# A change to a kernel

A Trainium2 kernel in Tile for eight cores. Each change is traced through the code before it is run; then its result is given, and at the end why.

## The inputs

From the reference program:

~~~python
kernel_name = 'mk_adaln_d1_jaxref_r4_48d38d'
~~~

The reference program's inputs, by name, type and shape, before any split over the cores:

~~~text
L0_attn_x: bfloat16 [4, 1024, 256]
L0_attn_w_qkv: bfloat16 [768, 256]
L0_attn_b_qkv: bfloat16 [768]
L0_attn_w_o: bfloat16 [256, 256]
L0_attn_b_o: bfloat16 [256]
L0_ffn_gate_weight: bfloat16 [32, 256]
L0_ffn_e_score_correction_bias: bfloat16 [32]
L0_ffn_experts_gate_up: bfloat16 [32, 256, 256]
L0_ffn_experts_down: bfloat16 [32, 256, 128]
L0_ffn_shared_gate_w: bfloat16 [256, 256]
L0_ffn_shared_up_w: bfloat16 [256, 256]
L0_ffn_shared_down_w: bfloat16 [256, 256]
L0_c: bfloat16 [4, 256]
L0_wmod: bfloat16 [256, 1536]
~~~

## The kernel

This version passes the check below. Parts that the changes do not touch are left out, as marked.

~~~python
import concourse.tile as tile
from concourse import mybir, bass
AF = mybir.ActivationFunctionType
ALU = mybir.AluOpType
AX = mybir.AxisListType
BF = mybir.dt.bfloat16
F16 = mybir.dt.float16
F32 = mybir.dt.float32
F32R = mybir.dt.float32r
DEN_LO = 1e3
DEN_HI = 2.5e30
B8 = ("core_a", "core_b", "hbm")
def input_shard_spec():
    return {
        "L0_attn_x": (("core_a", "core_b"), None, None),
        "L0_attn_w_qkv": ("hbm", None),
        "L0_attn_b_qkv": ("hbm",),
        "L0_c": (("core_a", "core_b"), None),
    }
def kernel(tc, ins, outs):
    nc = tc.nc
    x_d = ins["L0_attn_x"]
    with (
        tc.sbuf_pool(name="cst", bufs=1) as cst,
        tc.sbuf_pool(name="wrk", bufs=2) as wrk,
        tc.psum_pool(name="psS", bufs=2) as psS,
        tc.psum_pool(name="psG", bufs=3) as psG,
        tc.psum_pool(name="psO", bufs=1) as psO,
        tc.tile_pool(name="drm", bufs=2, space=bass.MemoryType.DRAM) as drm,
    ):
        x_sb = wrk.tile([128, 8, 256], BF, name="x_sb", tag="xs", bufs=1)
# ... lines 32 to 34 left out
        c_col = cst.tile([128, 2], BF, name="c_col")
        nc.scalar.dma_start(out=c_col[:], in_=ins["L0_c"][0].rearrange("(k p) -> p k", p=128))
        wmod = cst.tile([128, 2, 1536], BF, name="wmod")
        wmv = ins["L0_wmod"][:].rearrange("(k p) n -> p k n", p=128)
        nc.sync.dma_start(out=wmod[:, :, 0:512], in_=wmv[:, :, 0:512])
        wqT = cst.tile([128, 2, 384], BF, name="wqT")
        nc.sync.dma_start_transpose(wqT[:], ins["L0_attn_w_qkv"][:])
        b_all = cst.tile([128, 384], BF, name="b_all")
        nc.gpsimd.dma_start(out=b_all[:], in_=ins["L0_attn_b_qkv"][:].rearrange("(o n) -> o n", o=1).broadcast_to([128, 384]))
        nc.sync.dma_start(out=wmod[:, :, 512:1536], in_=wmv[:, :, 512:1536])
        bo_b = cst.tile([128, 256], BF, name="bo_b")
        nc.gpsimd.dma_start(out=bo_b[:], in_=ins["L0_attn_b_o"][:].rearrange("(o n) -> o n", o=1).broadcast_to([128, 256]))
        eb_b = cst.tile([128, 32], BF, name="eb_b")
        nc.gpsimd.dma_start(out=eb_b[:], in_=ins["L0_ffn_e_score_correction_bias"][:].rearrange("(o n) -> o n", o=1).broadcast_to([128, 32]))
        xo = cst.tile([128, 4, 256], BF, name="xo")
        pid = nc.gpsimd.partition_id()
        nc.gpsimd.dma_start(out=xo[:], in_=x_d[0, bass.ds((pid % 2) * 512, 512), :].rearrange("(k p) d -> p k d", p=128))
        woT = cst.tile([128, 2, 256], BF, name="woT")
        nc.sync.dma_start_transpose(woT[:], ins["L0_attn_w_o"][:])
        gtT = cst.tile([128, 2, 32], BF, name="gtT")
        nc.sync.dma_start_transpose(gtT[:], ins["L0_ffn_gate_weight"][:])
        guT = cst.tile([128, 2, 34 * 256], BF, name="guT")
        dnT = cst.tile([128, 34 * 256], BF, name="dnT")
# ... lines 58 to 66 left out
        ones = cst.tile([128, 512], BF, name="ones")
        idf = cst.tile([128, 128], F32, name="idf")
        wq = cst.tile([128, 2, 8, 32], F32R, name="wq")
        wk = cst.tile([128, 2, 8, 32], F32R, name="wk")
        wv = cst.tile([128, 2, 8, 16], BF, name="wv")
        E = cst.tile([128, 128], BF, name="E")
        onesf = cst.tile([128, 1], F32, name="onesf")
        eps = cst.tile([128, 1], F32, name="eps")
        tiny = cst.tile([128, 1], F32, name="tiny")
        mhalf = cst.tile([128, 1], F32, name="mhalf")
        OY = psO.tile([128, 512], F32, name="OY")
        Ov = OY[:, 0:136].rearrange("p (h r d) -> p h r d", h=2, r=4)
        Yv = OY[:, 256:512]
        br2 = cst.tile([1, 2, 8, 32], BF, name="br2")
        V = cst.tile([128, 8, 8, 17], F16, name="V")
        idb = cst.tile([128, 128], BF, name="idb")
        nidx = cst.tile([128, 32], F32, name="nidx")
        ec = cst.tile([128, 2], F32, name="ec")
        sc2 = cst.tile([128, 2, 2], BF, name="sc2")
        mcol = cst.tile([128, 8], F32, name="mcol")
        bcol = cst.tile([128, 5], F32, name="bcol")
        rmask = cst.tile([128, 1], F32, name="rmask")
        st = cst.tile([128, 8, 6], F32, name="st")
        mv = cst.tile([128, 8, 2], F32, name="mv")
        rstd = cst.tile([128, 8], F32, name="rstd")
        nmr = cst.tile([128, 8], F32, name="nmr")
        z = wrk.tile([128, 8, 256], F32, name="z", tag="big")
        E0 = wrk.tile([128, 4096], F32R, name="E0", tag="ev", bufs=1)
        hT = E0[:, 0:2048].rearrange("p (k n) -> p k n", k=2)
        early = [E0[:, 2048 + 512 * i:2560 + 512 * i].bitcast(F32) for i in range(4)]
        KT = cst.tile([128, 2, 1024], F32R, name="KT")
        QT = cst.tile([128, 2, 1024], F32R, name="QT")
        hq = hT.rearrange("p k (s b a) -> p k a b s", b=2, a=8)
        kmh0 = cst.tile([128, 2, 2], F32, name="kmh0")
        kmh1 = cst.tile([128, 2, 2], F32, name="kmh1")
        hT16 = wrk.tile([128, 2, 1024], F16, name="hT16", tag="big")
        def warm(n):
            wm = psG.tile([128, 512], F32, name="wm", tag="gu")
            for _ in range(n):
                nc.tensor.matmul(wm[:], lhsT=ones[:, 0:128], rhs=ones[:], start=True, stop=True)
        def mod_cols(g):
            pm = psG.tile([128, 512], F32, name="pm", tag="gu")
            for n in range(4):
                blk = 6 * g + n
                for k in range(2):
                    nc.tensor.matmul(pm[:, 2 * n:2 * n + 2], lhsT=wmod[:, k, blk * 128:(blk + 1) * 128], rhs=sc2[:, k, :], start=(k == 0), stop=(k == 1))
            yield
            mtmp = wrk.tile([128, 8], F32, name="mtmp")
            nc.vector.tensor_copy(mtmp[:], pm[:, :8])
            mt = mtmp[:].rearrange("p (n t) -> p n t", t=2)
            nc.vector.tensor_tensor(mcol[:, 4 * g:4 * g + 4], mt[:, :, 0], mt[:, :, 1], op=ALU.add)
            nc.vector.tensor_scalar(mcol[:, 4 * g + 2:4 * g + 4], mcol[:, 4 * g + 2:4 * g + 4], 1.0, None, op0=ALU.add)
        def bn(t):
            nc.vector.bn_stats(st[:, t, :], x_sb[:, t, :])
        def aggr(hf):
            for t in range(4 * hf, 4 * hf + 4):
                nc.vector.bn_aggr(mv[:, t, :], st[:, t, :])
            h4 = slice(4 * hf, 4 * hf + 4)
            nc.scalar.activation(rstd[:, h4], mv[:, h4, 1], AF.Ln, bias=eps[:])
            nc.scalar.activation(rstd[:, h4], rstd[:, h4], AF.Exp, scale=-0.5)
        def set_nmr(hf):
            h4 = slice(4 * hf, 4 * hf + 4)
            nc.vector.scalar_tensor_tensor(nmr[:, h4], in0=mv[:, h4, 0], scalar=-1.0, in1=rstd[:, h4], op0=ALU.mult, op1=ALU.mult)
        def set_z(t, eng):
            if eng == "a":
                nc.scalar.activation(z[:, t, :], x_sb[:, t, :], AF.Identity, scale=rstd[:, t:t + 1], bias=nmr[:, t:t + 1])
            else:
                nc.vector.tensor_scalar(z[:, t, :], x_sb[:, t, :], rstd[:, t:t + 1], nmr[:, t:t + 1], op0=ALU.mult, op1=ALU.add)
        def tr_z(hf):
            pz = psS.tile([128, 2, 512], F32, name="pz", tag="S")
            for i in range(4):
                for k in range(2):
                    nc.tensor.transpose(pz[:, k, i * 128:(i + 1) * 128], z[:, 4 * hf + i, k * 128:(k + 1) * 128], idf[:])
            return pz
        def set_hT(hf, pz):
            sl = slice(hf * 512, hf * 512 + 512)
            nc.scalar.activation(hT[:, 0, sl], pz[:, 0, :], AF.Identity, scale=mcol[:, 2:3], bias=mcol[:, 0:1])
            nc.vector.tensor_scalar(hT[:, 1, sl], pz[:, 1, :], mcol[:, 3:4], mcol[:, 1:2], op0=ALU.mult, op1=ALU.add)
            nc.gpsimd.tensor_copy(hT16[:, :, sl], hT[:, :, sl])
        def key_range(kmh):
            km = wrk.tile([128, 2], F32, name="km")
            nc.vector.tensor_tensor(km[:, 0:1], kmh[:, 0, 0:1], kmh[:, 0, 1:2], op=ALU.max)
            nc.vector.tensor_tensor(km[:, 1:2], kmh[:, 1, 0:1], kmh[:, 1, 1:2], op=ALU.min)
            nc.vector.tensor_tensor(km[:], km[:], km[:], op=ALU.mult)
            Ek = wrk.tile([128, 2, 128], BF, name="Ek")
            for i in range(2):
                nc.vector.tensor_scalar(Ek[:, i, :], E[:], km[:, i:i + 1], km[:, i:i + 1], op0=ALU.mult, op1=ALU.mult)
            return Ek
        def mm_k(qd, hf):
            pk = psG.tile([128, 512], F32, name="pk", tag="gu")
            for k in range(2):
                nc.tensor.matmul(pk[:], lhsT=wk[:, k, qd * 4:qd * 4 + 4, :], rhs=hT[:, k, hf * 512:hf * 512 + 512], start=(k == 0), stop=(k == 1))
            return pk
        def mm_q(qd, hf):
            pq = psG.tile([128, 512], F32, name="pq", tag="gu")
            for r2 in range(2):
                o = pq[:].rearrange("p (a b s) -> p a b s", a=4, b=2)[:, :, r2, :]
                for k in range(2):
                    nc.tensor.matmul(o, lhsT=wq[:, k, qd * 4:qd * 4 + 4, :], rhs=hq[:, k, hf * 4:hf * 4 + 4, r2, :], start=(k == 0), stop=(k == 1))
            return pq
        def q_act(hf, pq):
            q_sb, q2 = early[hf], early[2 + hf]
            nc.scalar.activation(q_sb, pq[:], AF.Identity, bias=bcol[:, 0:1])
            nc.scalar.activation(q2, q_sb, AF.Square)
            q4 = wrk.tile([128, 3, 512], BF, name="q4")
            nc.scalar.activation(q4[:, 2, :], q2, AF.Square)
            return q_sb, q4
        def q_split(q_sb, q4):
            nc.vector.scalar_tensor_tensor(q4[:, 0, :], in0=q_sb, scalar=0.0, in1=q4[:, 2, :], op0=ALU.is_gt, op1=ALU.mult)
            nc.gpsimd.tensor_tensor(q4[:, 1, :], q4[:, 2, :], q4[:, 0, :], op=ALU.subtract)
        def calc_c(hf, q4, Ek):
            pc = psG.tile([128, 512], F32, name="pc", tag="gu")
            for i in range(2):
                nc.tensor.matmul(pc[:], lhsT=Ek[:, i, :], rhs=q4[:, i, :], start=(i == 0), stop=(i == 1))
            c1 = early[2 + hf]
            nc.scalar.activation(c1, pc[:], AF.Ln, bias=tiny[:])
            nc.scalar.activation(c1, c1, AF.Exp, scale=0.25)
            return c1
        def set_QT(qd, hf, c1, q_sb):
            nc.vector.scalar_tensor_tensor(QT[:, qd, hf * 512:hf * 512 + 512], in0=c1, scalar=rmask[:], in1=q_sb, op0=ALU.mult, op1=ALU.add)
        def mm_v(g):
            pv = psG.tile([128, 4, 8, 16], F32, name="pv", tag="gu")
            for i in range(4):
                t = 4 * g + i
                for k in range(2):
                    nc.tensor.matmul(pv[:, i], lhsT=hT16[:, k, t * 128:(t + 1) * 128], rhs=wv[:, k, :, :], start=(k == 0), stop=(k == 1))
            return pv
        bva = b_all[:].rearrange("p (h c) -> p h c", c=48)
        bv4 = bva[:, :, 32:48].rearrange("p (o h) c -> p o h c", o=1).broadcast_to([128, 4, 8, 16])
        def set_V(g, pv):
            nc.vector.tensor_tensor(V[:, 4 * g:4 * g + 4, :, 0:16], pv[:], bv4, op=ALU.add)
        wqv = wqT[:].rearrange("p k (h c) -> p k h c", c=48)
        brv = b_all[0:1].rearrange("o (h c) -> o h c", c=48)
        with tc.manual_schedule(engines={mybir.EngineType.PE, mybir.EngineType.Activation, mybir.EngineType.DVE}):
# ... lines 201 to 250 left out
            pb = psG.tile([128, 512], F32, name="pb", tag="gu")
# ... lines 252 to 270 left out
            for hf in range(2):
                sl = slice(hf * 512, hf * 512 + 512)
                nc.vector.tensor_reduce(kmh0[:, 0, hf:hf + 1], KT[:, 0, sl], axis=AX.X, op=ALU.max)
                nc.vector.tensor_reduce(kmh0[:, 1, hf:hf + 1], KT[:, 0, sl], axis=AX.X, op=ALU.min)
                if hf == 0:
                    pq1 = mm_q(0, 1)
# ... lines 277 to 288 left out
            c1 = calc_c(1, q1[1], Ek0)
            set_QT(0, 1, c1, q1[0])
        nc.gpsimd.tensor_copy(idb[:], idf[:])
        nc.gpsimd.iota(nidx[:], pattern=[[-1, 32]], base=0, channel_multiplier=0, allow_small_or_imprecise_dtypes=True)
        nc.gpsimd.tensor_scalar(nidx[:], nidx[:], 1e-30, 0.0, op0=ALU.mult, op1=ALU.add)
        KTs = cst.tile([128, 2, 1024], F32R, name="KTs")
        QTs = cst.tile([128, 2, 1024], F32R, name="QTs")
        def prep():
# ... lines 297 to 299 left out
            for _ in mc:
                pass
            gtr = cst.tile([128, 2, 32], F32R, name="gtr")
            nc.gpsimd.tensor_copy(gtr[:], gtT[:])
            scb = wrk.tile([128, 2, 2, 128], BF, name="scb", bufs=1)
# ... lines 305 to 309 left out
            for n, off in ((0, 512), (1, 1280)):
                pg = psG.tile([128, 512], F32, name="pg", tag="gu")
                for k in range(2):
                    for j in range(2):
                        nc.tensor.matmul(pg[:, :256], lhsT=scb[:, k, j, :], rhs=wmod[:, k, off:off + 256], start=(k + j == 0), stop=(k + j == 2))
                yield
                gr = wrk.tile([128, 256], F32, name="gr", bufs=1)
                nc.vector.tensor_copy(gr[:], pg[:, :256])
                sg = wrk.tile([128, 256], F32, name="sg", bufs=1)
                nc.vector.tensor_scalar(sg[:], gr[:], 0.0, 2.0, op0=ALU.is_ge, op1=ALU.mult)
                ab = wrk.tile([128, 256], F32, name="ab", bufs=1)
# ... lines 321 to 323 left out
                gt = cst.tile([128, 256], F32, name=f"g{n}")
# ... lines 325 to 327 left out
            wo2 = cst.tile([128, 2, 256], F32R, name="wo2")
            for k in range(2):
                nc.gpsimd.tensor_tensor(wo2[:, k, :], woT[:, k, :], gab[0][:], op=ALU.mult)
            gabo = wrk.tile([128, 256], F32, name="gabo", bufs=1)
# ... lines 332 to 335 left out
        def prep_q1():
# ... lines 337 to 346 left out
            for hf in range(2):
# ... lines 348 to 353 left out
                q4 = wrk.tile([128, 3, 512], BF, name="q4")
# ... lines 355 to 369 left out
        def swap(qd):
            for T, Ts in ((KT, KTs), (QT, QTs)):
                for g in range(2):
                    nc.sync.dma_start(out=Ts[64 * g:64 * g + 64, qd, :].bitcast(F32), in_=T[64 - 64 * g:128 - 64 * g, qd, :].bitcast(F32))
        sml = {}
        xb = cst.tile([128, 4, 256], F32, name="xb")
        mine = cst.tile([128, 4, 256], BF, name="mine")
        den = cst.tile([128, 4, 2, 8], F32, name="den")
        x1s = cst.tile([128, 4, 256], F32, name="x1s")
        def out_proj(p, a):
            pa = psG.tile([128, 512], F32, name="pa", tag="gu")
            for h in range(2):
                nc.tensor.transpose(pa[:, h * 128:(h + 1) * 128], a[:, h].rearrange("p r d -> p (r d)"), idf[:])
            aT = wrk.tile([128, 2, 2, 64], F32R, name="aT")
            nc.vector.tensor_copy(aT[:].rearrange("p b h s -> p h b s"), pa[:, :256].rearrange("p (h b s) -> p h b s", h=2, b=2))
            po = psG.tile([128, 512], F32, name="po", tag="gu")
            for r2 in range(2):
                nc.tensor.matmul(po[:, :256], lhsT=aT[:, r2].rearrange("p h s -> p (h s)"), rhs=sml["wo2"][:, r2, :], start=(r2 == 0), stop=(r2 == 1))
            nc.vector.tensor_tensor(x1s[:, p, :], po[:, :256], xb[:, p, :], op=ALU.add)
        def S_emit(u):
            p, hf = u // 8, u // 4 % 2
            qd = p // 2
            S = [psS.tile([128, 1024], F32, name="S", tag="S") for _ in range(2)]
            Ps = []
            sl = slice(hf * 512, hf * 512 + 512)
            for g in range(2):
                t = 2 * (u % 4) + g
                for h in range(2):
                    if p == 0 or g == 0:
                        b, K, Q = 64 * (p % 2) + 32 * h, KT, QT
                    else:
                        b, K, Q = 64 * (1 - p % 2) + 32 * h, KTs, QTs
                    nc.tensor.matmul(S[g][:, h * 512:h * 512 + 512], lhsT=K[b:b + 32, qd, t * 128:(t + 1) * 128], rhs=Q[b:b + 32, qd, sl], start=True, stop=True)
            for g in range(2):
                P = wrk.tile([128, 2, 512], BF, name="P", bufs=4)
                nc.scalar.activation(P[:].rearrange("p a b -> p (a b)"), S[g][:], AF.Exp)
                Ps.append(P)
            return Ps
        def AV_emit(u, Ps):
            p = u // 8
            for g in range(2):
                t = 2 * (u % 4) + g
                for h in range(2):
                    for r in range(4):
                        nc.tensor.matmul(Ov[:, h, r, :], lhsT=Ps[g][:, h, r * 128:(r + 1) * 128], rhs=V[:, t, 2 * p + h, :],
                                         start=False, stop=(t == 7), skip_group_check=True)
        avals = {}
        def half_end(p, hf):
            if hf == 0:
                avals[p] = wrk.tile([128, 2, 8, 16], F32, name="a")
            a = avals[p]
            oc = wrk.tile([128, 2, 4, 17], F32, name="oc")
            nc.vector.tensor_copy(oc[:], Ov)
            nc.vector.memset(OY[:, 0:136], 0.0)
            nc.gpsimd.tensor_copy(den[:, p, hf, :].rearrange("p (h r) -> p h r", h=2), oc[:, :, :, 16])
            rec = wrk.tile([128, 2, 4], F32, name="rec")
            nc.vector.reciprocal(rec[:], oc[:, :, :, 16])
            for h in range(2):
                nc.vector.tensor_tensor(a[:, h, 4 * hf:4 * hf + 4, :], oc[:, h, :, 0:16],
                                        rec[:, h].rearrange("p (r o) -> p r o", o=1).broadcast_to([128, 4, 16]), op=ALU.mult)
        chunk = {}
        def chain(p, redo=False):
            a = avals[p]
            yield "S"
            pa = psG.tile([128, 512], F32, name="pa", tag="gu")
            for h in range(2):
                nc.tensor.transpose(pa[:, h * 128:(h + 1) * 128], a[:, h].rearrange("p r d -> p (r d)"), idf[:])
            yield "W"
            aT = wrk.tile([128, 2, 2, 64], F32R, name="aT")
            nc.vector.tensor_copy(aT[:].rearrange("p b h s -> p h b s"), pa[:, :256].rearrange("p (h b s) -> p h b s", h=2, b=2))
            yield "S"
            x1 = x1s[:, p, :]
            po = psG.tile([128, 512], F32, name="po", tag="gu")
            for r2 in range(2):
                nc.tensor.matmul(po[:, :256], lhsT=aT[:, r2].rearrange("p h s -> p (h s)"), rhs=sml["wo2"][:, r2, :], start=(r2 == 0), stop=(r2 == 1))
            yield "W"
            nc.vector.tensor_tensor(x1, po[:, :256], xb[:, p, :], op=ALU.add)
            yield
            s6 = wrk.tile([128, 6], F32, name="s6")
            nc.vector.bn_stats(s6[:], x1)
            yield
            m2 = wrk.tile([128, 2], F32, name="m2")
            nc.vector.bn_aggr(m2[:], s6[:])
            yield
            ve = wrk.tile([128, 1], F32, name="ve")
            nc.vector.tensor_scalar(ve[:], m2[:, 1:2], 1e-5, None, op0=ALU.add)
            rs = wrk.tile([128, 1], F32, name="rs")
            nc.gpsimd.tensor_tensor(rs[:], ve[:], mhalf[:], op=ALU.pow)
            yield "W"
            z2 = wrk.tile([128, 256], F32, name="z2")
            nc.vector.tensor_scalar(z2[:], x1, m2[:, 0:1], rs[:], op0=ALU.subtract, op1=ALU.mult)
            yield "S"
            pz2 = psG.tile([128, 512], F32, name="pz2", tag="gu")
            h2r = wrk.tile([128, 2, 128], F32R, name="h2r")
            h2 = chunk[p]["h2"] if redo and p not in done else wrk.tile([128, 2, 128], BF, name="h2")
            for k in range(2):
                nc.tensor.transpose(pz2[:, k * 128:(k + 1) * 128], z2[:, k * 128:(k + 1) * 128], idf[:])
            yield "W"
            for k in range(2):
                nc.vector.tensor_scalar(h2r[:, k, :], pz2[:, k * 128:(k + 1) * 128], mcol[:, 6 + k:7 + k], mcol[:, 4 + k:5 + k], op0=ALU.mult, op1=ALU.add)
            nc.gpsimd.tensor_copy(h2[:], h2r[:])
            if not redo:
                chunk[p] = dict(h2=h2)
            chunk[p]["h2"] = h2
            yield "S"
            pr = psG.tile([128, 512], F32, name="pr", tag="gu")
            for k in range(2):
                nc.tensor.matmul(pr[:, :32], lhsT=h2r[:, k, :], rhs=sml["gtr"][:, k, :], start=(k == 0), stop=(k == 1))
            sc = wrk.tile([128, 32], F32, name="sc")
            nc.scalar.activation(sc[:], pr[:, :32], AF.Exp, scale=-1.0)
            if not redo:
                queue.extend((p, n) for n in range(17))
            yield "S"
            nc.vector.tensor_scalar(sc[:], sc[:], 1.0, None, op0=ALU.add)
            yield
            nc.vector.reciprocal(sc[:], sc[:])
            yield
            sf = wrk.tile([128, 32], F32, name="sf")
            nc.vector.tensor_tensor(sf[:], sc[:], eb_b[:], op=ALU.add)
            yield
            gs = wrk.tile([128, 8], F32, name="gs")
            nc.vector.tensor_reduce(gs[:], sf[:].rearrange("p (g e) -> p g e", e=4), axis=AX.X, op=ALU.max)
            yield
            m8 = wrk.tile([128, 8], F32, name="m8")
            nc.vector.max(m8[:], gs[:])
            yield
            gm = wrk.tile([128, 8], F32, name="gm")
            nc.vector.tensor_scalar(gm[:], gs[:], m8[:, 3:4], None, op0=ALU.is_ge)
            yield
            nc.vector.tensor_tensor(sf[:].rearrange("p (g e) -> p g e", e=4), sf[:].rearrange("p (g e) -> p g e", e=4),
# ... lines 500 to 503 left out
            m8b = wrk.tile([128, 8], F32, name="m8b")
            nc.vector.max(m8b[:], sf[:])
            yield
            wsum = wrk.tile([128, 1], F32, name="wsum")
            w = wrk.tile([128, 32], F32, name="w")
            nc.vector.scalar_tensor_tensor(w[:], in0=sf[:], scalar=m8b[:, 5:6], in1=sc[:], op0=ALU.is_ge, op1=ALU.mult, accum_out=wsum[:])
            yield
            nc.vector.tensor_scalar(wsum[:], wsum[:], 1e-20, None, op0=ALU.add)
            yield
            nc.vector.reciprocal(wsum[:], wsum[:])
            yield
            cmb = wrk.tile([128, 32], BF, name="cmb")
            nc.vector.tensor_scalar(cmb[:], w[:], wsum[:], 1.25, op0=ALU.mult, op1=ALU.mult)
            yield "S"
            pt = psG.tile([128, 1024], BF, name="pt", tag="gu")
            nc.tensor.transpose(pt[:32, :128], cmb[:], idb[:])
            yield "W"
            cT = wrk.tile([32, 128], BF, name="cT")
            nc.vector.tensor_copy(cT[:], pt[:32, :128])
            cb = cbs[p % 2]
            if p < 3 or redo:
                cd = drm.tile([32, 128], BF, name="cd")
                nc.sync.dma_start(out=cd[:], in_=cT[:])
                for g in range(2):
                    nc.sync.dma_start(out=cb[:, 16 * g:16 * g + 16, :], in_=cd[16 * g:16 * g + 16, :].rearrange("(o e) t -> o e t", o=1).broadcast_to([128, 16, 128]))
                if not redo:
                    timers.append([p, 6.5])
            else:
                yield "S"
                for g in range(8):
                    pcb = psG.tile([128, 4, 128], F32, name="pcb", tag="gu")
                    for e in range(4):
                        nc.tensor.matmul(pcb[:, e, :], lhsT=idb[0:32, 4 * g + e:4 * g + e + 1].broadcast_to([32, 128]), rhs=cT[:], start=True, stop=True)
                    nc.scalar.activation(cb[:, 4 * g:4 * g + 4, :], pcb[:], AF.Identity)
                    if g == 3:
                        yield "S"
            if p == 3 and not redo:
                chunk[p]["cb"] = cb
        cbs = [wrk.tile([128, 32, 128], BF, name=f"cb{i}", tag="big") for i in range(2)]
        queue = []
        half = []
        pend = []
        chains = []
        stuck = [None]
        timers = []
        def drip(n=1):
            for _ in range(n):
                if not chains or stuck[0] == "S":
                    return
                stuck[0] = next(chains[0], "E")
                if stuck[0] == "E":
                    chains.pop(0)
                    stuck[0] = None
        def hop():
            if stuck[0] == "S":
                stuck[0] = None
                drip()
        def pair(p, n):
            j = ([16] + list(range(16)))[n]
            h2 = chunk[p]["h2"]
            G = psG.tile([128, 2, 2, 128], F32, name="G", tag="gu")
# ... lines 565 to 569 left out
            th = wrk.tile([128, 256], BF, name="th", bufs=3)
            g2 = G[:, 0].rearrange("p e t -> p (e t)")
            nc.scalar.activation(th[:], g2, AF.Tanh, scale=0.5)
            w1 = wrk.tile([128, 256], BF, name="w1", bufs=3)
            nc.vector.scalar_tensor_tensor(w1[:], in0=th[:], scalar=1.0, in1=g2, op0=ALU.add, op1=ALU.mult)
            half.append((p, n, j, G, w1))
        def second():
            p, n, j, G, w1 = half.pop(0)
            u2 = G[:, 1].rearrange("p e t -> p (e t)")
            w2 = wrk.tile([128, 256], BF, name="w2", bufs=12)
            nc.vector.tensor_tensor(w2[:], w1[:], u2, op=ALU.mult)
            hand(p, n, j, w2[:])
        def hand(p, n, j, w2):
            hc = wrk.tile([128, 256], BF, name="hc", bufs=6)
            if j < 16:
                cb = cbs[p % 2]
                weigh.append(lambda: nc.gpsimd.tensor_tensor(hc[:], w2, cb[:, 2 * j:2 * j + 2, :].rearrange("p e t -> p (e t)"), op=ALU.mult))
            else:
                weigh.append(lambda: nc.gpsimd.tensor_scalar(hc[:], w2, 0.5, 0.0, op0=ALU.mult, op1=ALU.add))
            pend.append([p, n, j, hc, 0, w2])
        weigh = []
        def weights(most=2):
            k = 0
            for q in pend:
                if q[4] == 0 and weigh and (q[1] == 0 or "cb" in chunk[q[0]]) and k < most:
                    weigh.pop(0)()
                    q[4] = 1
                    k += 1
                elif q[4] == 0:
                    break
                else:
                    q[4] += 1
        def down():
            p, n, j, hc, _, _ = pend.pop(0)
            for e in range(2):
                nc.tensor.matmul(Yv, lhsT=hc[:, e * 128:(e + 1) * 128], rhs=dnT[:, (2 * j + e) * 256:(2 * j + e + 1) * 256], start=False, stop=(n == 16 and e == 1), skip_group_check=True)
            if n == 16:
                finish(p)
        def finish(p):
            yg = wrk.tile([128, 256], F32, name="yg")
            nc.vector.tensor_tensor(yg[:], Yv, sml["gb"][:], op=ALU.mult)
            if p < 3:
                nc.vector.memset(Yv, 0.0)
            nc.gpsimd.tensor_tensor(mine[:, p, :], yg[:], x1s[:, p, :], op=ALU.add)
            done.add(p)
        done = set()
        def check_den():
            ok = wrk.tile([128, 64], F32, name="ok", bufs=1)
            dv = den[:].rearrange("p a b c -> p (a b c)")
            nc.vector.tensor_scalar(ok[:], dv, DEN_LO, None, op0=ALU.is_ge)
            cnt = wrk.tile([128, 1], F32, name="cnt", bufs=1)
            nc.vector.scalar_tensor_tensor(ok[:], in0=dv, scalar=DEN_HI, in1=ok[:], op0=ALU.is_le, op1=ALU.mult, accum_out=cnt[:])
            yield
            pn = psG.tile([128, 512], F32, name="pn", tag="gu")
            nc.tensor.matmul(pn[0:1, 0:1], lhsT=cnt[:], rhs=onesf[:], start=True, stop=True)
            yield
            nc.vector.tensor_scalar(bad[:], pn[0:1, 0:1], -1.0, 8192.0, op0=ALU.mult, op1=ALU.add)
        bad = cst.tile([1, 1], mybir.dt.int32, name="bad")
        a_all = E0[:, 0:1024].bitcast(F32)
        def exact_attention():
            dq = drm.tile([2, 256, 1024], F32, name="dq", bufs=1)
            for i, T in enumerate((QT, KT)):
                nc.sync.dma_start(out=dq[i].rearrange("(q p) n -> p q n", p=128), in_=T[:].bitcast(F32))
            qk = E0[0:16, 1024:3072].rearrange("p (i n) -> p i n", i=2)
            Vx = wrk.tile([128, 8, 17], F16, name="Vx", tag="th", bufs=3)
            with tc.For_i(0, 8, 1) as ph:
                nc.sync.dma_start(out=qk.bitcast(F32), in_=dq[:, bass.ds(ph * 32, 16), :].rearrange("i p n -> p i n"))
                nc.gpsimd.tensor_copy(Vx[:], V[:, :, bass.ds(ph, 1), :].rearrange("p t o d -> p t (o d)"))
                with tc.For_i(0, 8, 1) as r:
                    S = psS.tile([128, 1024], F32, name="Sx", tag="S")
                    qx = E0[0:16, 3072:3200]
                    nc.vector.tensor_copy(qx, qk[:, 0, bass.ds(r * 128, 128)])
                    for n in range(2):
                        nc.tensor.matmul(S[:, n * 512:n * 512 + 512], lhsT=qx, rhs=qk[:, 1, n * 512:n * 512 + 512], start=True, stop=True)
                    mx = wrk.tile([128, 1], F32, name="mx", tag="wsum")
                    nc.vector.tensor_reduce(mx[:], S[:], axis=AX.X, op=ALU.max)
                    nc.vector.tensor_scalar(mx[:], mx[:], -1.0, None, op0=ALU.mult)
                    P = wrk.tile([128, 1024], BF, name="Px", tag="P", bufs=4)
                    nc.scalar.activation(P[:], S[:], AF.Exp, bias=mx[:])
                    pT = psG.tile([128, 1024], BF, name="pT", tag="gu")
                    for t in range(8):
                        nc.tensor.transpose(pT[:, t * 128:(t + 1) * 128], P[:, t * 128:(t + 1) * 128], idb[:])
                    PT = wrk.tile([128, 1024], BF, name="PTx", tag="P", bufs=4)
                    nc.vector.tensor_copy(PT[:], pT[:])
                    po = psG.tile([128, 512], F32, name="pox", tag="gu")
                    for t in range(8):
                        nc.tensor.matmul(po[:, 0:17], lhsT=PT[:, t * 128:(t + 1) * 128], rhs=Vx[:, t, :], start=(t == 0), stop=(t == 7))
                    rx = wrk.tile([128, 1], F32, name="rx", tag="wsum")
                    nc.vector.reciprocal(rx[:], po[:, 16:17])
                    nc.vector.tensor_scalar(a_all[:, bass.ds(ph * 128 + r * 16, 16)], po[:, 0:16], rx[:], None, op0=ALU.mult)
        def again(p, j, shared, w2=None, hc=None):
            h2 = chunk[p]["h2"]
            G = psG.tile([128, 2, 2, 128], F32, name="G", tag="gu")
            for gu in range(2):
                for e in range(2):
                    for k in range(2):
                        nc.tensor.matmul(G[:, gu, e, :], lhsT=guT[:, k, bass.ds(j * 512 + e * 256 + gu * 128, 128)], rhs=h2[:, k, :], start=(k == 0), stop=(k == 1))
            tw = wrk.tile([128, 2, 512], BF, name="tw", tag="P", bufs=4)
            th, w1 = tw[:, 0, 0:256], tw[:, 1, 0:256]
            g2, u2 = (G[:, i].rearrange("p e t -> p (e t)") for i in range(2))
            nc.scalar.activation(th, g2, AF.Tanh, scale=0.5)
            nc.vector.scalar_tensor_tensor(w1, in0=th, scalar=1.0, in1=g2, op0=ALU.add, op1=ALU.mult)
            w2 = tw[:, 0, 256:512] if w2 is None else w2
            nc.vector.tensor_tensor(w2, w1, u2, op=ALU.mult)
            if hc is False:
                return
            hc = tw[:, 1, 256:512] if hc is None else hc
            if shared:
                nc.gpsimd.tensor_scalar(hc, w2, 0.5, 0.0, op0=ALU.mult, op1=ALU.add)
            else:
                nc.gpsimd.tensor_tensor(hc, w2, cbs[p % 2][:, bass.ds(j * 2, 2), :].rearrange("p e t -> p (e t)"), op=ALU.mult)
            return hc
        def again_down(j, hc):
            for e in range(2):
                nc.tensor.matmul(Yv, lhsT=hc[:, e * 128:(e + 1) * 128], rhs=dnT[:, bass.ds(j * 512 + e * 256, 256)], start=False, stop=False, skip_group_check=True)
        def redo():
            assert not half and not chains
            nc.vector.memset(Yv, 0.0)
            exact_attention()
            for p in range(4):
                avals[p] = a_all[:, 256 * p:256 * p + 256].rearrange("p (h r d) -> p h r d", h=2, r=8)
                for _ in chain(p, True):
                    pass
                waiting = {v[1] for v in pend + queue if v[0] == p}
                downed = min(waiting) if waiting else 17
                if downed:
                    assert p == min(set(range(4)) - done) or p in done
                    again_down(16, again(p, 16, True))
                    with tc.For_i(0, downed - 1, 1) as j:
                        again_down(j, again(p, j, False))
                for v in pend:
                    if v[0] == p:
                        again(p, (v[1] - 1) % 17, v[1] == 0, v[5], v[3][:] if v[4] else False)
                if p in done:
                    finish(p)
        def downs(most, age=4):
            for _ in range(most):
                if pend and pend[0][4] >= age and pend[0][1] < 16:
                    down()
        def last_down():
            if pend and pend[0][4] >= 3 and pend[0][1] == 16:
                down()
                return True
        def moe_step(dt):
            for t in timers:
                t[1] -= dt
            while timers and timers[0][1] <= 0:
                p, _ = timers.pop(0)
                chunk[p]["cb"] = True
            if queue and len(pend) + len(half) < 12 and all("cb" in chunk[q] for q in {v[0] for v in pend + half} - {queue[0][0]}):
                pair(*queue.pop(0))
            if len(half) > 1 or (half and not queue):
                second()
            weights()
        def quad_step():
            for t in timers:
                t[1] -= 1.6
            while timers and timers[0][1] <= 0:
                p, _ = timers.pop(0)
                chunk[p]["cb"] = True
            if queue and len(weigh) < 6 and len(pend) < 11 and all("cb" in chunk[q] for q in {v[0] for v in pend} - {queue[0][0]}):
                take = [queue.pop(0)]
                if take[0][1] > 0 and queue and queue[0][0] == take[0][0]:
                    take.append(queue.pop(0))
                p = take[0][0]
                h2 = chunk[p]["h2"]
                js = [([16] + list(range(16)))[n] for _, n in take]
                ex = [2 * j + e for j in js for e in range(2)]
                w = 128 * len(ex)
                G = psS.tile([128, 2, 512], F32, name="G4", tag="S")
                for gu in range(2):
                    for i, e in enumerate(ex):
                        for k in range(2):
                            o = e * 256 + gu * 128
                            nc.tensor.matmul(G[:, gu, i * 128:(i + 1) * 128], lhsT=guT[:, k, o:o + 128], rhs=h2[:, k, :], start=(k == 0), stop=(k == 1))
                tw = wrk.tile([128, 2, 512], BF, name="tw", tag="P", bufs=4)
                th, w1 = tw[:, 0], tw[:, 1]
                nc.scalar.activation(th[:, :w], G[:, 0, :w], AF.Tanh, scale=0.5)
                nc.vector.scalar_tensor_tensor(w1[:, :w], in0=th[:, :w], scalar=1.0, in1=G[:, 0, :w], op0=ALU.add, op1=ALU.mult)
                drip(1)
                w2 = wide[len(wide_used) % 4]
                wide_used.append(0)
                nc.vector.tensor_tensor(w2[:, :w], w1[:, :w], G[:, 1, :w], op=ALU.mult)
                for (_, n), j in zip(take, js):
                    i = 256 * take.index((p, n))
                    hand(p, n, j, w2[:, i:i + 256])
            weights(4)
        pr0 = prep()
        pr1 = prep_q1()
        swap(0)
        with tc.manual_schedule(engines={mybir.EngineType.PE, mybir.EngineType.Activation, mybir.EngineType.DVE}):
            Ps = {0: S_emit(0)}
            for u in range(32):
# ... lines 763 to 765 left out
                if end:
                    moe_step(1.3)
                    moe_step(1.3)
                drip(2)
                AV_emit(u, Ps.pop(u))
                if u < 15:
                    for _ in range(2):
                        next(pr1, None)
                if u % 4 == 3:
                    half_end(u // 8, u // 4 % 2)
                hop()
                drip(5)
                if not end:
                    moe_step(1.3)
                    moe_step(1.3)
                downs(3)
                if u < 7:
                    next(pr0, None)
                    next(pr0, None)
                if u % 8 == 7:
                    chains.append(chain(u // 8))
                hop()
            while half:
                second()
            wt = wrk.tile([128, 4, 512], BF, name="wt", tag="xs", bufs=1)
            wide = [wt[:, i] for i in range(4)]
            wide_used = []
            test = check_den()
            def tail():
                last_down()
                drip(6)
                quad_step()
                downs(4, 3)
                hop()
            while chains:
                tail()
                next(test, None)
            for _ in test:
                pass
        flag = nc.values_load(bad[0:1, 0:1], min_val=0, max_val=8192)
        with tc.If(flag > 0):
            redo()
        with tc.manual_schedule(engines={mybir.EngineType.PE, mybir.EngineType.Activation, mybir.EngineType.DVE}):
            while queue or pend:
                tail()
        every = wrk.tile([128, 4, 8, 256], BF, name="every", tag="ev", bufs=1)
        ov = outs[0][:].rearrange("b s d -> (b s) d").rearrange("(r k p) f -> p k r f", r=8, k=4)
        with tc.collective(replica_groups=[list(range(8))], shared_outs=[every[:]], sems=4) as cc:
            for k in range(4):
                cc.remote_dma_broadcast_einops(every[:, k], mine[:, k], remote_sem=cc.sems[k], repeat="R p f -> S p R f")
            for k in range(4):
                cc.wait_inc(cc.sems[k], 16, acquire=[every[:, k]])
# ... lines 818 to 820 left out
~~~

## The check

Each version is built for the chip and then run in the instruction-level simulator with its race detector on. The run must end, and the outputs must be finite and agree with the reference within bounds. A version can fail by a data race, a semaphore race, a deadlock, NaN or inf, wrong values, a read of memory that it has not written, or a refusal by the build. The simulator fills memory that was never written with NaN and refuses most reads of bytes that still belong to an earlier tile. Tile gives a tile its slot at its first write; tiles of one tag take their slots in the order in which the code first writes them, while other ready work may be reordered; a deadlock over slots is found when the kernel is built.

## Change 1, to the kernel above

~~~diff
--- before.py
+++ after.py
@@ -1,3 +1,4 @@
+import math
 import concourse.tile as tile
 from concourse import mybir, bass
 AF = mybir.ActivationFunctionType
@@ -7,7 +8,7 @@
 F16 = mybir.dt.float16
 F32 = mybir.dt.float32
 F32R = mybir.dt.float32r
-DEN_LO = 1e3
+DEN_LO = 8.7e-27
 DEN_HI = 2.5e30
 B8 = ("core_a", "core_b", "hbm")
 def input_shard_spec():
@@ -80,6 +81,7 @@
         br2 = cst.tile([1, 2, 8, 32], BF, name="br2")
         V = cst.tile([128, 8, 8, 17], F16, name="V")
         idb = cst.tile([128, 128], BF, name="idb")
+        etile = cst.tile([128, 32], F32, name="etile")
         nidx = cst.tile([128, 32], F32, name="nidx")
         ec = cst.tile([128, 2], F32, name="ec")
         sc2 = cst.tile([128, 2, 2], BF, name="sc2")
@@ -289,6 +291,7 @@
             c1 = calc_c(1, q1[1], Ek0)
             set_QT(0, 1, c1, q1[0])
         nc.gpsimd.tensor_copy(idb[:], idf[:])
+        nc.gpsimd.memset(etile[:], math.e)
         nc.gpsimd.iota(nidx[:], pattern=[[-1, 32]], base=0, channel_multiplier=0, allow_small_or_imprecise_dtypes=True)
         nc.gpsimd.tensor_scalar(nidx[:], nidx[:], 1e-30, 0.0, op0=ALU.mult, op1=ALU.add)
         KTs = cst.tile([128, 2, 1024], F32R, name="KTs")
@@ -376,16 +379,6 @@
         mine = cst.tile([128, 4, 256], BF, name="mine")
         den = cst.tile([128, 4, 2, 8], F32, name="den")
         x1s = cst.tile([128, 4, 256], F32, name="x1s")
-        def out_proj(p, a):
-            pa = psG.tile([128, 512], F32, name="pa", tag="gu")
-            for h in range(2):
-                nc.tensor.transpose(pa[:, h * 128:(h + 1) * 128], a[:, h].rearrange("p r d -> p (r d)"), idf[:])
-            aT = wrk.tile([128, 2, 2, 64], F32R, name="aT")
-            nc.vector.tensor_copy(aT[:].rearrange("p b h s -> p h b s"), pa[:, :256].rearrange("p (h b s) -> p h b s", h=2, b=2))
-            po = psG.tile([128, 512], F32, name="po", tag="gu")
-            for r2 in range(2):
-                nc.tensor.matmul(po[:, :256], lhsT=aT[:, r2].rearrange("p h s -> p (h s)"), rhs=sml["wo2"][:, r2, :], start=(r2 == 0), stop=(r2 == 1))
-            nc.vector.tensor_tensor(x1s[:, p, :], po[:, :256], xb[:, p, :], op=ALU.add)
         def S_emit(u):
             p, hf = u // 8, u // 4 % 2
             qd = p // 2
@@ -428,8 +421,8 @@
                 nc.vector.tensor_tensor(a[:, h, 4 * hf:4 * hf + 4, :], oc[:, h, :, 0:16],
                                         rec[:, h].rearrange("p (r o) -> p r o", o=1).broadcast_to([128, 4, 16]), op=ALU.mult)
         chunk = {}
-        def chain(p, redo=False):
-            a = avals[p]
+        def chain(p, a=None, redo=None, cb=None):
+            a = avals[p] if a is None else a
             yield "S"
             pa = psG.tile([128, 512], F32, name="pa", tag="gu")
             for h in range(2):
@@ -438,12 +431,12 @@
             aT = wrk.tile([128, 2, 2, 64], F32R, name="aT")
             nc.vector.tensor_copy(aT[:].rearrange("p b h s -> p h b s"), pa[:, :256].rearrange("p (h b s) -> p h b s", h=2, b=2))
             yield "S"
-            x1 = x1s[:, p, :]
+            x1 = row(x1s, p)
             po = psG.tile([128, 512], F32, name="po", tag="gu")
             for r2 in range(2):
                 nc.tensor.matmul(po[:, :256], lhsT=aT[:, r2].rearrange("p h s -> p (h s)"), rhs=sml["wo2"][:, r2, :], start=(r2 == 0), stop=(r2 == 1))
             yield "W"
-            nc.vector.tensor_tensor(x1, po[:, :256], xb[:, p, :], op=ALU.add)
+            nc.vector.tensor_tensor(x1, po[:, :256], row(xb, p), op=ALU.add)
             yield
             s6 = wrk.tile([128, 6], F32, name="s6")
             nc.vector.bn_stats(s6[:], x1)
@@ -461,7 +454,7 @@
             yield "S"
             pz2 = psG.tile([128, 512], F32, name="pz2", tag="gu")
             h2r = wrk.tile([128, 2, 128], F32R, name="h2r")
-            h2 = chunk[p]["h2"] if redo and p not in done else wrk.tile([128, 2, 128], BF, name="h2")
+            h2 = redo or wrk.tile([128, 2, 128], BF, name="h2")
             for k in range(2):
                 nc.tensor.transpose(pz2[:, k * 128:(k + 1) * 128], z2[:, k * 128:(k + 1) * 128], idf[:])
             yield "W"
@@ -470,13 +463,16 @@
             nc.gpsimd.tensor_copy(h2[:], h2r[:])
             if not redo:
                 chunk[p] = dict(h2=h2)
-            chunk[p]["h2"] = h2
             yield "S"
             pr = psG.tile([128, 512], F32, name="pr", tag="gu")
             for k in range(2):
                 nc.tensor.matmul(pr[:, :32], lhsT=h2r[:, k, :], rhs=sml["gtr"][:, k, :], start=(k == 0), stop=(k == 1))
             sc = wrk.tile([128, 32], F32, name="sc")
-            nc.scalar.activation(sc[:], pr[:, :32], AF.Exp, scale=-1.0)
+            if not redo and p < 3:
+                nc.scalar.activation(sc[:], pr[:, :32], AF.Exp, scale=-1.0)
+            else:
+                nc.vector.tensor_scalar(sc[:], pr[:, :32], -1.0, None, op0=ALU.mult)
+                nc.gpsimd.tensor_tensor(sc[:], etile[:], sc[:], op=ALU.pow)
             if not redo:
                 queue.extend((p, n) for n in range(17))
             yield "S"
@@ -520,8 +516,8 @@
             yield "W"
             cT = wrk.tile([32, 128], BF, name="cT")
             nc.vector.tensor_copy(cT[:], pt[:32, :128])
-            cb = cbs[p % 2]
-            if p < 3 or redo:
+            cb = cb or cbs[p % 2]
+            if redo or p < 3:
                 cd = drm.tile([32, 128], BF, name="cd")
                 nc.sync.dma_start(out=cd[:], in_=cT[:])
                 for g in range(2):
@@ -537,7 +533,7 @@
                     nc.scalar.activation(cb[:, 4 * g:4 * g + 4, :], pcb[:], AF.Identity)
                     if g == 3:
                         yield "S"
-            if p == 3 and not redo:
+            if not redo and p == 3:
                 chunk[p]["cb"] = cb
         cbs = [wrk.tile([128, 32, 128], BF, name=f"cb{i}", tag="big") for i in range(2)]
         queue = []
@@ -605,13 +601,16 @@
                 nc.tensor.matmul(Yv, lhsT=hc[:, e * 128:(e + 1) * 128], rhs=dnT[:, (2 * j + e) * 256:(2 * j + e + 1) * 256], start=False, stop=(n == 16 and e == 1), skip_group_check=True)
             if n == 16:
                 finish(p)
+        def row(T, p):
+            return T[:, p, :] if isinstance(p, int) else T[:, bass.ds(p, 1), :].rearrange("q o d -> q (o d)")
         def finish(p):
             yg = wrk.tile([128, 256], F32, name="yg")
             nc.vector.tensor_tensor(yg[:], Yv, sml["gb"][:], op=ALU.mult)
-            if p < 3:
-                nc.vector.memset(Yv, 0.0)
-            nc.gpsimd.tensor_tensor(mine[:, p, :], yg[:], x1s[:, p, :], op=ALU.add)
-            done.add(p)
+            if isinstance(p, int):
+                if p < 3:
+                    nc.vector.memset(Yv, 0.0)
+                done.add(p)
+            nc.gpsimd.tensor_tensor(row(mine, p), yg[:], row(x1s, p), op=ALU.add)
         done = set()
         def check_den():
             ok = wrk.tile([128, 64], F32, name="ok", bufs=1)
@@ -657,51 +656,45 @@
                     rx = wrk.tile([128, 1], F32, name="rx", tag="wsum")
                     nc.vector.reciprocal(rx[:], po[:, 16:17])
                     nc.vector.tensor_scalar(a_all[:, bass.ds(ph * 128 + r * 16, 16)], po[:, 0:16], rx[:], None, op0=ALU.mult)
-        def again(p, j, shared, w2=None, hc=None):
-            h2 = chunk[p]["h2"]
+        def again(j, h2, cb=None):
             G = psG.tile([128, 2, 2, 128], F32, name="G", tag="gu")
             for gu in range(2):
                 for e in range(2):
                     for k in range(2):
                         nc.tensor.matmul(G[:, gu, e, :], lhsT=guT[:, k, bass.ds(j * 512 + e * 256 + gu * 128, 128)], rhs=h2[:, k, :], start=(k == 0), stop=(k == 1))
             tw = wrk.tile([128, 2, 512], BF, name="tw", tag="P", bufs=4)
-            th, w1 = tw[:, 0, 0:256], tw[:, 1, 0:256]
+            th, w1, w2, hc = tw[:, 0, 0:256], tw[:, 1, 0:256], tw[:, 0, 256:512], tw[:, 1, 256:512]
             g2, u2 = (G[:, i].rearrange("p e t -> p (e t)") for i in range(2))
             nc.scalar.activation(th, g2, AF.Tanh, scale=0.5)
             nc.vector.scalar_tensor_tensor(w1, in0=th, scalar=1.0, in1=g2, op0=ALU.add, op1=ALU.mult)
-            w2 = tw[:, 0, 256:512] if w2 is None else w2
             nc.vector.tensor_tensor(w2, w1, u2, op=ALU.mult)
-            if hc is False:
-                return
-            hc = tw[:, 1, 256:512] if hc is None else hc
-            if shared:
+            if cb is None:
                 nc.gpsimd.tensor_scalar(hc, w2, 0.5, 0.0, op0=ALU.mult, op1=ALU.add)
             else:
-                nc.gpsimd.tensor_tensor(hc, w2, cbs[p % 2][:, bass.ds(j * 2, 2), :].rearrange("p e t -> p (e t)"), op=ALU.mult)
-            return hc
-        def again_down(j, hc):
+                nc.gpsimd.tensor_tensor(hc, w2, cb[:, bass.ds(j * 2, 2), :].rearrange("p e t -> p (e t)"), op=ALU.mult)
             for e in range(2):
                 nc.tensor.matmul(Yv, lhsT=hc[:, e * 128:(e + 1) * 128], rhs=dnT[:, bass.ds(j * 512 + e * 256, 256)], start=False, stop=False, skip_group_check=True)
         def redo():
-            assert not half and not chains
-            nc.vector.memset(Yv, 0.0)
+            assert not half and not chains and all(q[0] == 3 for q in queue) and len(queue) == 17
             exact_attention()
-            for p in range(4):
-                avals[p] = a_all[:, 256 * p:256 * p + 256].rearrange("p (h r d) -> p h r d", h=2, r=8)
-                for _ in chain(p, True):
+            for _ in chain(3, a_all[:, 768:1024].rearrange("p (h r d) -> p h r d", h=2, r=8), chunk[3]["h2"], cbs[1]):
+                pass
+            with tc.For_i(0, 3, 1) as p:
+                ax = wrk.tile([128, 256], F32, name="ax", tag="z2")
+                nc.vector.tensor_copy(ax[:], a_all[:, bass.ds(p * 256, 256)])
+                hx = wrk.tile([128, 2, 128], BF, name="hx", tag="th", bufs=3)
+                for _ in chain(p, ax[:].rearrange("p (h r d) -> p h r d", h=2, r=8), hx, cbs[0]):
                     pass
-                waiting = {v[1] for v in pend + queue if v[0] == p}
-                downed = min(waiting) if waiting else 17
-                if downed:
-                    assert p == min(set(range(4)) - done) or p in done
-                    again_down(16, again(p, 16, True))
-                    with tc.For_i(0, downed - 1, 1) as j:
-                        again_down(j, again(p, j, False))
-                for v in pend:
-                    if v[0] == p:
-                        again(p, (v[1] - 1) % 17, v[1] == 0, v[5], v[3][:] if v[4] else False)
-                if p in done:
-                    finish(p)
+                nc.vector.memset(Yv, 0.0)
+                again(16, hx)
+                with tc.For_i(0, 16, 1) as j:
+                    again(j, hx, cbs[0])
+                finish(p)
+            for v in pend:
+                assert v[0] == 2
+                nc.vector.memset(v[3][:] if v[4] else v[5], 0.0)
+            if 2 in done:
+                nc.vector.memset(Yv, 0.0)
         def downs(most, age=4):
             for _ in range(most):
                 if pend and pend[0][4] >= age and pend[0][1] < 16:
@@ -727,7 +720,7 @@
             while timers and timers[0][1] <= 0:
                 p, _ = timers.pop(0)
                 chunk[p]["cb"] = True
-            if queue and len(weigh) < 6 and len(pend) < 11 and all("cb" in chunk[q] for q in {v[0] for v in pend} - {queue[0][0]}):
+            if queue and (queue[0][0] < 3 or gate) and len(weigh) < 6 and len(pend) < 11 and all("cb" in chunk[q] for q in {v[0] for v in pend} - {queue[0][0]}):
                 take = [queue.pop(0)]
                 if take[0][1] > 0 and queue and queue[0][0] == take[0][0]:
                     take.append(queue.pop(0))
@@ -737,19 +730,19 @@
                 ex = [2 * j + e for j in js for e in range(2)]
                 w = 128 * len(ex)
                 G = psS.tile([128, 2, 512], F32, name="G4", tag="S")
+                tw = wrk.tile([128, 2, 512], BF, name="tw", tag="P", bufs=4)
                 for gu in range(2):
                     for i, e in enumerate(ex):
                         for k in range(2):
                             o = e * 256 + gu * 128
                             nc.tensor.matmul(G[:, gu, i * 128:(i + 1) * 128], lhsT=guT[:, k, o:o + 128], rhs=h2[:, k, :], start=(k == 0), stop=(k == 1))
-                tw = wrk.tile([128, 2, 512], BF, name="tw", tag="P", bufs=4)
-                th, w1 = tw[:, 0], tw[:, 1]
-                nc.scalar.activation(th[:, :w], G[:, 0, :w], AF.Tanh, scale=0.5)
-                nc.vector.scalar_tensor_tensor(w1[:, :w], in0=th[:, :w], scalar=1.0, in1=G[:, 0, :w], op0=ALU.add, op1=ALU.mult)
-                drip(1)
+                    if gu == 0:
+                        nc.scalar.activation(tw[:, 0, :w], G[:, 0, :w], AF.Silu)
+                        hop()
+                        drip(4)
                 w2 = wide[len(wide_used) % 4]
                 wide_used.append(0)
-                nc.vector.tensor_tensor(w2[:, :w], w1[:, :w], G[:, 1, :w], op=ALU.mult)
+                nc.vector.scalar_tensor_tensor(w2[:, :w], in0=tw[:, 0, :w], scalar=2.0, in1=G[:, 1, :w], op0=ALU.mult, op1=ALU.mult)
                 for (_, n), j in zip(take, js):
                     i = 256 * take.index((p, n))
                     hand(p, n, j, w2[:, i:i + 256])
@@ -789,15 +782,19 @@
                 second()
             wt = wrk.tile([128, 4, 512], BF, name="wt", tag="xs", bufs=1)
             wide = [wt[:, i] for i in range(4)]
-            wide_used = []
+            wide_used, gate = [], []
             test = check_den()
+            nc.scalar.preload_act_table_set("silu_and_others")
             def tail():
                 last_down()
                 drip(6)
                 quad_step()
+                hop()
+                drip(4)
                 downs(4, 3)
                 hop()
-            while chains:
+                drip(4)
+            while chains or any(q[0] == 2 for q in queue):
                 tail()
                 next(test, None)
             for _ in test:
@@ -805,6 +802,7 @@
         flag = nc.values_load(bad[0:1, 0:1], min_val=0, max_val=8192)
         with tc.If(flag > 0):
             redo()
+        gate.append(0)
         with tc.manual_schedule(engines={mybir.EngineType.PE, mybir.EngineType.Activation, mybir.EngineType.DVE}):
             while queue or pend:
                 tail()
~~~

### Trace

1. The hunks, in order.
 - `import math`, `DEN_LO = 8.7e-27`: the lower bound in `check_den`.
 - `etile` [128,32] F32 (128 bytes a partition), set by a GpSimd memset.
 - `out_proj` removed.
 - `chain(p, a, redo, cb)`: `redo` is now a tile or None; `row(...)` views of `x1s` and `xb`; for p = 3 or a redo, `Exp` becomes a Vector negate and a GpSimd `pow`.
 - `row` and `finish`: p may be a loop register.
 - `again` and `redo` rewritten: tags P, th, z2, gu; banks of `Yv`; `cbs`.
 - `quad_step`: `gate`, `Silu` into `tw[:, 0]` between the two halves of the matmuls, `hop` and `drip(4)` there.
 - Tail: `gate`, an activation table preload, more `hop`/`drip`, a longer first loop, `gate.append(0)` after the `If`.

2. Names. `row` is defined after `chain`, but the body runs only at `next`, after `def row`. `gate` is assigned before the first `tail()`. `out_proj` has no caller in the printed lines, and `chain` holds the same work. `etile` is written by the memset before `pow` reads it, under the same tile. These close.

3. The `pow` path. `nc.vector.tensor_scalar(sc[:], pr[:, :32], -1.0, ...)` reads PSUM on VectorE, which is legal. `pow` reads only SBUF (`etile`, `sc`); the Trainium skill's PSUM page bars GpSimd from PSUM, and no PSUM operand is here. Base e to the power -x equals the old `Exp` with scale -1. The in-place output has the same layout as its input, element for element. The following `tensor_scalar(sc, sc, 1.0)` on VectorE reads Pool's output through the same tile, so Tile waits. Each Q7 core reads partitions it also owns.

4. Silu algebra. Old: w2 = (tanh(g/2)+1)·g·u = 2·sigmoid(g)·g·u. New: `in0=tw[:, 0], scalar=2.0, op0=mult, in1=G[:, 1], op1=mult` = 2·silu(g)·u. Equal apart from rounding. VectorE takes one PSUM tensor, `G[:, 1]`; `tw` is SBUF. Legal.

5. Does `Silu` on `G[:, 0]` collide with the matmuls into `G[:, 1]`? `G` is [128,2,512] F32; each half is 2048 bytes, one whole bank. The second half writes another bank, so no collision. If `w` = 256, only the first 1024 bytes of each bank are used, and the reads stop at `:w`. A first-matmul flag clears bits in its own bank only. Closed.

6. Can the chain steps between the halves cause a cycle? Suppose p = 3 is at its transpose into `pz2`. PE order: four or eight gate matmuls, `pz2` transposes, then the up matmuls. The transposes need `z2`, from VectorE work issued earlier in the code. `w2` on VectorE comes after the dripped VectorE work and needs the up matmuls, issued before it. Every wait points backwards in code order.
 Slots: `G4` has two slots (tag S), and the previous one is released by the previous `w2`. `tw` has four (tag P), first written by `Silu` and released by `w2`; no P tile is written in between. Tag gu has three: `chain` holds at most one tile over a yield, `check_den` one more (`pn`). In the `pcb` loop the fourth tile waits on an `Identity` already issued. No cycle.

7. hc slots (six). Per `tail`, at most two entries are added. If two are weighed a tail, after `weights` the ages are 3,3,2,2,1,1: six live. Then `downs(4, 3)` retires two before the next weighing. A catch-up of four in one call can ask for more, but the blocked operations are on Pool, which is not under manual order, while `pow` and `h2` copies are ready work. The entry n = 16 waits for the next `last_down`, issued at the start of the next tail; no chunk 3 entries follow it before the gate. Does this raise the demand? The gate lowers it.

8. Loop end. `while chains or any(q[0] == 2 for q in queue)`: first trip, `chains` holds chunk 3 and the queue perhaps some chunk 2 entries. Each tail runs `drip(6)`, `hop`, `drip(4)` and so moves the chain through its "S" yields. Middle trip: chunk 3 extends `queue` by 17; `queue[0][0] < 3` admits only chunk 2 while any stands ahead, and `take` adds a second entry only of the same chunk. Last trip: chunk 2 is gone, the chain has ended and `chunk[3]["cb"]` is set. The `queue` then has exactly 17 entries of chunk 3, so the assertion in `redo` holds at build. Chunk 2 entries blocked by a missing "cb" move because `timers` fall 1.6 per tail. The loop ends.

9. `assert v[0] == 2` for `pend`. `pend` is first in, first out; `quad_step` adds only with at most 10 present, at most two at a time, and `moe_step` calls `pair` only while `pend` and `half` together hold fewer than 12, so at most 12. The last 17 added are of chunk 2, so none of chunk 1 can remain. `half` was emptied by `while half`. The assertion holds.

10. After the `If`: `gate.append(0)`, 17 entries of chunk 3, and `cbs[1]` ready. With n = 0 one entry is taken, then pairs: 1 + 8 trips. `pend` drains by `downs` and `last_down`. `Yv` is zeroed in `finish(2)`, before the downs of chunk 3. Ends.

11. The redo body, built even when skipped. `h2 = redo or ...` and `cb or cbs[p % 2]` short-circuit when tiles are given, if a tile object counts as true; the printed lines do not define its truth value. With a register p, `avals[p]`, `p < 3`, `p == 3` and `cbs[p % 2]` are all behind short circuits or an `a is None` test. `ax` has the size of `z2` (1024 bytes, two slots) and `hx` that of `th` (512 bytes). `row` yields [128,256] by one dynamic index, as the `V` slice in `exact_attention` is shaped.

12. Redo values. For p = 0..2: `Yv` zeroed, shared expert, 16 trips of `again(j, hx, cbs[0])`, `finish(p)`. Chunk 2 if unfinished: `Yv` keeps its full sum and the pending entries are zeroed (`v[3]` if weighed, else `v[5]`, later multiplied by finite weights), so the later `finish(2)` gives the same sum. If finished, `Yv` is zeroed for chunk 3. Chunk 3's `h2` and `cbs[1]` are rewritten before use. Consistent on both branches.

13. `DEN_LO`. A smaller bound only makes the redo rarer. A denominator of 1e-26 is a normal fp32 sum of bf16 exponentials, whose exponent range matches fp32, so the quotient keeps its relative accuracy. The reference values themselves are not at risk from skipping it, unless individual terms flush, and 8.7e-27 is well above about 1e-38.

14. Activation tables. `Silu` is listed by the Trainium skill's ScalarE page; the set name `silu_and_others` is not. That page says a missing function is normally prevented, since the back end places loads before activations that need one. After the preload, the non-redo path uses `Silu` and `Identity`, and the latter is filler in every set. The redo uses `Exp` and `Tanh`; whether the merge after the `If` reloads rests on that placement, and the branch is taken only on bad denominators.

15. Space grows by 128 bytes a partition for `etile`; the total cannot be formed with lines left out. Lines of `chain`, `pair` and `half_end` left out do not name changed variables in the parts shown.

16. Weighing. No fault was found. The riskiest new access is `Silu` reading `G[:, 0]` while PE goes on in the same tile; the shape [128, 2, 512] F32 puts the halves in separate banks. Remaining doubt lies with the preload call, tile truthiness and the dynamic views in `redo`. The forecast is that it passes.

Verdict before the run: it passes the check (chance of passing: 77 in 100).

### Result

The version passed the check.

## Why change 1 passed

A near version deadlocked:

~~~text
concourse.bass_interp.DeadlockException: Deadlock detected!
Tile h2_2716 (needed by I-2721, InstTensorCopy from kernel.py::473) is waiting for a slot of tag 'h2' (without tag= or offset=, a tile's tag is its name) of pool 'wrk' (bufs=2); all of that tag's slots are held by h2_1942, h2_2445.
If the tiles on a line above must be live at the same time, raise bufs= for their tag or give some of them another tag.
Core 0, ins I-2757, InstMatmult from kernel.py::673 deadlocked waiting for instruction I-2721, InstTensorCopy from kernel.py::473 to complete in instruction I-2757
[cut]
~~~

From that version to this one (the hunks that bear on the fault; 12 others are left out):

~~~diff
--- before.py
+++ after.py
@@ -465,5 +455,5 @@
             pz2 = psG.tile([128, 512], F32, name="pz2", tag="gu")
             h2r = wrk.tile([128, 2, 128], F32R, name="h2r")
-            h2 = chunk[p]["h2"] if redo and p not in done else wrk.tile([128, 2, 128], BF, name="h2")
+            h2 = redo or wrk.tile([128, 2, 128], BF, name="h2")
             for k in range(2):
                 nc.tensor.transpose(pz2[:, k * 128:(k + 1) * 128], z2[:, k * 128:(k + 1) * 128], idf[:])
@@ -673,41 +664,36 @@
                         nc.tensor.matmul(G[:, gu, e, :], lhsT=guT[:, k, bass.ds(j * 512 + e * 256 + gu * 128, 128)], rhs=h2[:, k, :], start=(k == 0), stop=(k == 1))
             tw = wrk.tile([128, 2, 512], BF, name="tw", tag="P", bufs=4)
-            th, w1 = tw[:, 0, 0:256], tw[:, 1, 0:256]
+            th, w1, w2, hc = tw[:, 0, 0:256], tw[:, 1, 0:256], tw[:, 0, 256:512], tw[:, 1, 256:512]
             g2, u2 = (G[:, i].rearrange("p e t -> p (e t)") for i in range(2))
             nc.scalar.activation(th, g2, AF.Tanh, scale=0.5)
             nc.vector.scalar_tensor_tensor(w1, in0=th, scalar=1.0, in1=g2, op0=ALU.add, op1=ALU.mult)
-            w2 = tw[:, 0, 256:512] if w2 is None else w2
             nc.vector.tensor_tensor(w2, w1, u2, op=ALU.mult)
-            if hc is False:
-                return
-            hc = tw[:, 1, 256:512] if hc is None else hc
-            if shared:
+            if cb is None:
                 nc.gpsimd.tensor_scalar(hc, w2, 0.5, 0.0, op0=ALU.mult, op1=ALU.add)
             else:
-                nc.gpsimd.tensor_tensor(hc, w2, cbs[p % 2][:, bass.ds(j * 2, 2), :].rearrange("p e t -> p (e t)"), op=ALU.mult)
-            return hc
-        def again_down(j, hc):
+                nc.gpsimd.tensor_tensor(hc, w2, cb[:, bass.ds(j * 2, 2), :].rearrange("p e t -> p (e t)"), op=ALU.mult)
             for e in range(2):
                 nc.tensor.matmul(Yv, lhsT=hc[:, e * 128:(e + 1) * 128], rhs=dnT[:, bass.ds(j * 512 + e * 256, 256)], start=False, stop=False, skip_group_check=True)
         def redo():
-            assert not half and not chains
-            nc.vector.memset(Yv, 0.0)
+            assert not half and not chains and all(q[0] == 3 for q in queue) and len(queue) == 17
             exact_attention()
-            for p in range(4):
-                avals[p] = a_all[:, 256 * p:256 * p + 256].rearrange("p (h r d) -> p h r d", h=2, r=8)
-                for _ in chain(p, True):
+            for _ in chain(3, a_all[:, 768:1024].rearrange("p (h r d) -> p h r d", h=2, r=8), chunk[3]["h2"], cbs[1]):
+                pass
+            with tc.For_i(0, 3, 1) as p:
+                ax = wrk.tile([128, 256], F32, name="ax", tag="z2")
+                nc.vector.tensor_copy(ax[:], a_all[:, bass.ds(p * 256, 256)])
+                hx = wrk.tile([128, 2, 128], BF, name="hx", tag="th", bufs=3)
+                for _ in chain(p, ax[:].rearrange("p (h r d) -> p h r d", h=2, r=8), hx, cbs[0]):
                     pass
-                waiting = {v[1] for v in pend + queue if v[0] == p}
-                downed = min(waiting) if waiting else 17
-                if downed:
-                    assert p == min(set(range(4)) - done) or p in done
-                    again_down(16, again(p, 16, True))
-                    with tc.For_i(0, downed - 1, 1) as j:
-                        again_down(j, again(p, j, False))
-                for v in pend:
-                    if v[0] == p:
-                        again(p, (v[1] - 1) % 17, v[1] == 0, v[5], v[3][:] if v[4] else False)
-                if p in done:
-                    finish(p)
+                nc.vector.memset(Yv, 0.0)
+                again(16, hx)
+                with tc.For_i(0, 16, 1) as j:
+                    again(j, hx, cbs[0])
+                finish(p)
+            for v in pend:
+                assert v[0] == 2
+                nc.vector.memset(v[3][:] if v[4] else v[5], 0.0)
+            if 2 in done:
+                nc.vector.memset(Yv, 0.0)
         def downs(most, age=4):
             for _ in range(most):
@@ -809,5 +795,5 @@
                 hop()
                 drip(4)
-            while chains:
+            while chains or any(q[0] == 2 for q in queue):
                 tail()
                 next(test, None)
~~~

The easiest place to break was the `h2` tag of `wrk`, two slots, around the `If`. The near version's redo chain wrote `h2 = chunk[p]["h2"] if redo and p not in done else wrk.tile(...)`, so a finished chunk allocated a fresh `h2`. Its message says that `h2_2716` waits while `h2_1942` and `h2_2445` hold both slots. Those are likely the tiles of chunks 2 and 3. Its `while chains:` could stop with chunk 2 still queued or pending, and chunk 3 was not finished there either. For an unfinished chunk that redo loop rewrites and reads the chunk's old `h2`, and it reaches chunks 2 and 3 last, so uses of both tiles came after the write that needed a third slot. `I-2757`, a matmul into `G` in `again` (line 673 opens that hunk), then waited for the copy `I-2721`, which is `nc.gpsimd.tensor_copy(h2[:], h2r[:])` at line 473.

Here `h2 = redo or wrk.tile(...)` allocates no `h2` in the redo. Chunk 3 rewrites `chunk[3]["h2"]`; chunks 0 to 2 use `hx`, in tag `th` with three slots. The longer `while chains or any(q[0] == 2 for q in queue)` also takes chunk 2's gate and up matmuls before the `If`. The rule, from the message: a tile waits until a slot of its tag is released.

The kernel before change 1 has the same `h2` expression. What protected it was likely that chunk 2 was finished by the `If`, leaving one slot to rotate; not run.

On a chip. No chip run of this version is shown, and a pass in the simulator leaves that open.

The trace in hindsight. No step that bears on the verdict is false; step 15 has one slip, since it names `half_end` among the parts with lines left out although all of it is printed. Yet the pass was reached without the slot count that matters. Step 11 noted the sizes of `hx` and `th` and the short circuit of `redo or`, but did not ask who holds the two `h2` slots across the `If`. Step 8 showed that chunk 2 leaves the queue, without tying that to `h2`. The pass settles that the build accepts tile truthiness, the register-indexed views and the preload call. It does not show the redo arm's values: whether `flag > 0` occurred is not printed. Step 14's reload question after the `If` also stays open. Step 15 left the space total open because of the left-out lines; the pass settles that the tiles fit.

To carry over. When a rarely taken arm reuses a helper that allocates tiles, count for each tag the tiles written before that arm whose uses come in it or after it, and check that a slot remains for what the arm allocates.
